# A change to a kernel

A Trainium2 kernel in raw Bass. Each change is traced through the code before it is run; then its result is given, and at the end why.

## The inputs

From the reference program:

~~~python
kernel_name = 'mk_cond_seq_d4_seqx_r4_5aba22'
~~~

The reference program's inputs, by name, type and shape:

~~~text
x: float32 [8, 256, 256]
cond_1024: float32 [8, 256]
L0_cond_W_ada: float32 [256, 1536]
L0_cond_b_ada: float32 [1536]
L0_cond_Wq: float32 [256, 256]
L0_cond_bq: float32 [256]
L0_cond_Wk: float32 [256, 256]
L0_cond_bk: float32 [256]
L0_cond_Wv: float32 [256, 256]
L0_cond_bv: float32 [256]
L0_cond_Wo: float32 [256, 256]
L0_cond_bo: float32 [256]
L0_cond_W1: float32 [256, 1024]
L0_cond_b1: float32 [1024]
L0_cond_W2: float32 [1024, 256]
L0_cond_b2: float32 [256]
L1_cond_Wqkv: float32 [256, 768]
L1_cond_Wproj: float32 [256, 256]
L1_cond_bproj: float32 [256]
L1_cond_W1: float32 [256, 1024]
L1_cond_b1: float32 [1024]
L1_cond_W2: float32 [1024, 256]
L1_cond_b2: float32 [256]
L1_cond_g1: float32 [256]
L1_cond_be1: float32 [256]
L1_cond_g2: float32 [256]
L1_cond_be2: float32 [256]
L1_cond_Wada: float32 [256, 1536]
L1_cond_bada: float32 [1536]
L2_cond_ln_g: float32 [256]
L2_cond_ln_b: float32 [256]
L2_cond_Wg: float32 [256, 256]
L2_cond_bg: float32 [256]
L2_cond_Wb: float32 [256, 256]
L2_cond_bb: float32 [256]
L2_cond_Wqkv: float32 [768, 256]
L2_cond_bqkv: float32 [768]
L2_cond_Wp: float32 [256, 256]
L2_cond_bp: float32 [256]
L2_cond_W1: float32 [1024, 256]
L2_cond_b1: float32 [1024]
L2_cond_W2: float32 [256, 1024]
L2_cond_b2: float32 [256]
L3_cond_Wqkv: float32 [256, 768]
L3_cond_bqkv: float32 [768]
L3_cond_Wproj: float32 [256, 256]
L3_cond_bproj: float32 [256]
L3_cond_W1: float32 [256, 1024]
L3_cond_b1: float32 [1024]
L3_cond_W2: float32 [1024, 256]
L3_cond_b2: float32 [256]
L3_cond_Wt: float32 [256, 1536]
L3_cond_bt: float32 [1536]
L3_cond_g1: float32 [256]
L3_cond_be1: float32 [256]
L3_cond_g2: float32 [256]
L3_cond_be2: float32 [256]
~~~

## The kernel

This version passes the check below. Parts that the changes do not touch are left out, as marked.

~~~python
from contextlib import ExitStack
import numpy as np
import concourse.bass as bass
from concourse import mybir
P = 128
B, N, D, H, FF = 8, 256, 256, 16, 1024
HD = D // H
T = N // P
KT = D // P
FT = FF // P
PAIRS = H // 2
GROUPS = 4
LAYERS = 4
STEPS = LAYERS * B
HAS_MLP = (True, True, False, True)
CAUSAL = (False, True, False, False)
QKV_BIAS = (True, False, True, True)
SCORE_SCALE = (HD ** -0.5, HD ** -0.5, 1.0, HD ** -0.5)
EPS = 1e-5
MASKED = -1e30
KB = 3 * 2 * HD
KM = KB + 2
# ... lines 23 to 25 left out
ALU = mybir.AluOpType
ACT = mybir.ActivationFunctionType
AX = mybir.AxisListType
VECS = {}
# ... lines 30 to 37 left out
NVEC = sum(c for _, c in VECS.values())
O_QKV, O_O = 0, KT * 3 * D
O_1 = O_O + KT * D
O_2 = O_1 + KT * FF
WCOLS = O_2 + FT * D
ADA = 6 * D
NROW = 5
NPAR = 4
class Step:
    def __init__(self, off, reg=None):
        self.off, self.reg = off, reg
        self.layer, self.par = off // B, off % 2
    def back(self, n):
        return Step(self.off - n, self.reg)
    def ahead(self, n):
        return Step(self.off + n, self.reg)
    @property
    def exists(self):
        return self.reg is not None or 0 <= self.off < STEPS
    @property
    def seq(self):
        b = self.off % B
        return b if self.reg is None else self.reg + b
    @property
    def wrapped_seq(self):
        return self.seq if self.reg is None else (self.reg + self.off % B) % B
    def _value(self, first, per, c):
        value = first * per + c
        if self.reg is None:
            return value
        assert value > 0
        return self.reg * per + value
    def count(self, per, c):
        return self._value(self.off, per, c)
    def mlp(self, per, c):
        return self._value(self.off - (B if self.layer > 2 else 0), per, c)
def cond_seq_blocks(nc, x, cond_t, vecs, rows, ada, weights, out):
    par_dram = nc.dram_tensor("par_dram", (LAYERS, B, NPAR, D), F32).ap()
    qk_dram = nc.dram_tensor("qk_dram", (2, 4, 2 * HD, PAIRS, N), F32).ap()
    with ExitStack() as ctx:
        def sb(name, shape, dt=F32):
            return ctx.enter_context(nc.sbuf_tensor(name, shape, dt))
        def sem(name):
            return ctx.enter_context(nc.semaphore(name))
# ... lines 82 to 98 left out
        xn2 = sb("xn2", [P, T, D])
        ht1 = sb("ht1", [P, KT, N])
        ht2 = sb("ht2", [P, KT, N])
# ... lines 102 to 111 left out
        hid = sb("hid", [P, FT, N])
# ... lines 113 to 125 left out
        dense = [ctx.enter_context(nc.psum_tensor(f"dense{i}", [P, 512], F32)) for i in range(2)]
        s_bank = [ctx.enter_context(nc.psum_tensor(f"s_bank{i}", [P, 512], F32)) for i in range(2)]
        st_bank = [ctx.enter_context(nc.psum_tensor(f"st_bank{i}", [P, 512], F32)) for i in range(2)]
        o_bank = [ctx.enter_context(nc.psum_tensor(f"o_bank{i}", [P, 512], F32)) for i in range(2)]
# ... lines 130 to 132 left out
        consts, cleared, stacks_filled = sem("consts"), sem("cleared"), sem("stacks_filled")
# ... lines 134 to 138 left out
        ln2_stats, ln2_mv, ln2_veps, ln2_rstd, xn2_done = (
            sem(n) for n in ("ln2_stats", "ln2_mv", "ln2_veps", "ln2_rstd", "xn2_done"))
        ht1_ps, ht1_sb, q_ps, k_ps, v_ps = (sem(n) for n in ("ht1_ps", "ht1_sb", "q_ps", "k_ps", "v_ps"))
        q_hi_sb, q_lo_sb, k_hi_sb, k_lo_sb, v_sb = (
            sem(n) for n in ("q_hi_sb", "q_lo_sb", "k_hi_sb", "k_lo_sb", "v_sb"))
        qk_spill, stack_ld = sem("qk_spill"), sem("stack_ld")
        s_ps, s_max, max_hi, max_lo, max_ps, max_sb, max_ld = (
# ... lines 146 to 150 left out
        mod1_now, mod2_now = sem("mod1_now"), sem("mod2_now")
        ht2_ps, ht2_sb, w1_ps, gelu_sb, w2_ps, prod2, xg2, x2_done = (
            sem(n) for n in ("ht2_ps", "ht2_sb", "w1_ps", "gelu_sb", "w2_ps", "prod2", "xg2", "x2_done"))
        out_st = sem("out_st")
        def col(l, name, i):
            c = VECS[l, name][0] + i
            return vec[:, c:c + 1]
        def w_qkv(l, kt, c0, c1):
            return w_sb[l % 2][:, O_QKV + kt * 3 * D + c0:O_QKV + kt * 3 * D + c1]
        def w_o(l, kt):
            return w_sb[l % 2][:, O_O + kt * D:O_O + (kt + 1) * D]
        def w_1(l, kt, j):
            return w_sb[l % 2][:, O_1 + kt * FF + j * P:O_1 + kt * FF + (j + 1) * P]
        def w_2(l, j):
            return w_sb[l % 2][:, O_2 + j * D:O_2 + (j + 1) * D]
        def wait(eng, s, value):
            if not isinstance(value, int) or value > 0:
                eng.wait_ge(s, value)
        def run_steps(eng, step, boundary):
            for l in range(LAYERS):
                step(Step(l * B))
                boundary(l)
                first = 1 if 0 < l < LAYERS - 1 else 3
                for b in range(1, first):
                    step(Step(l * B + b))
                with eng.Fori(0, B - 1 - first, 2) as r:
                    r = nc.s_assert_within(r, 0, B - 3 - first, skip_runtime_bounds_check_because="the loop's last value")
                    step(Step(l * B + first, r))
                    step(Step(l * B + first + 1, r))
                step(Step(l * B + B - 1))
        def split3(ap):
            return ap.rearrange("p (a n) -> p a n", a=2)
        block = ctx.enter_context(nc.Block())
        @block.sync
        def _(sp):
# ... lines 186 to 194 left out
            def store_rows(l):
                sp.wait_ge(mod_done, l + 1)
                sp.dma_start(par_dram[l], row_out[:]).then_inc(par_st, 16)
            def next_modulation(l):
                if l < LAYERS:
                    sp.wait_ge(mod_done, l)
                    n = 1 if l == 2 else 3
                    sp.dma_start(ada_sb[:, :, 0:n * 2 * D], ada[l]).then_inc(ada_ld, 16)
                    sp.dma_start(row_in[:], rows[l].partition_broadcast(B)).then_inc(row_ld, 16)
            def spill_and_stack(a):
                for part, tile, ready in ((0, q_hi, q_hi_sb), (1, q_lo, q_lo_sb), (2, k_hi, k_hi_sb), (3, k_lo, k_lo_sb)):
                    wait(sp, ready, a.count(1, 1))
                    dst = qk_dram[a.par, part].rearrange("r (t j) n -> j r t n", j=4)
                    sp.dma_start(dst, tile[:]).then_inc(qk_spill, 16)
                wait(sp, qk_spill, a.count(64, 64))
                for quad, part in enumerate((0, 0, 1)):
                    for e in range(2):
                        r0 = quad * 2 * HD + e * HD
                        src = qk_dram[a.par, part, e * HD:(e + 1) * HD]
                        dst = q_stack[a.par][r0:r0 + HD].rearrange("r (p e) n -> r p e n", e=2)[:, :, e, :]
                        sp.dma_start(dst, src).then_inc(stack_ld, 16)
                for quad, part in enumerate((2, 3, 2)):
                    r0 = quad * 2 * HD
                    sp.dma_start(k_stack[a.par][r0:r0 + 2 * HD], qk_dram[a.par, part]).then_inc(stack_ld, 16)
            def max_rows(g, half):
                wait(sp, max_sb, g.count(2, half + 1))
                h0 = half * H // 2
                for part in range(2):
                    dst = q_stack[g.par][KB + part:KB + part + 1, h0:h0 + H // 2, :]
                    src = max_t[half][part * H // 2:(part + 1) * H // 2, :]
                    sp.dma_start(dst, src).then_inc(max_ld, 16)
            def step(g):
                a, done = g.ahead(1), g.back(2)
                max_rows(g, 0)
                sp.wait_ge(par_st, 16 * (g.layer + 1))
                src = par_dram[g.layer].rearrange("b r d -> b (r d)")[bass.ds(g.seq, 1) if g.reg is not None else slice(g.seq, g.seq + 1)]
                sp.dma_start(par_sb[g.par][:].rearrange("p r d -> p (r d)"),
                             src.rearrange("b n -> (b n)").partition_broadcast(P)).then_inc(par_ld, 16)
                if done.exists and done.layer == LAYERS - 1:
                    store(done)
                if a.exists:
                    spill_and_stack(a)
                max_rows(g, 1)
            def store(c):
                b = c.seq
                if c.reg is None:
                    sp.dma_start(out[b].rearrange("(t p) d -> p t d", p=P), x_sb[:, b]).then_inc(out_st, 16)
                else:
                    dst = out[bass.ds(b, 1)].rearrange("b (t p) d -> p (b t) d", p=P)
                    sp.dma_start(dst, x_sb[:, bass.ds(b, 1)].rearrange("p b t d -> p (b t) d")).then_inc(out_st, 16)
            def boundary(l):
                if l + 1 < LAYERS:
                    wait(sp, x2_done, Step(l * B - 1).count(1, 1))
                    wait(sp, proj_ps, Step(l * B - 1).count(1, 1))
                    sp.wait_ge(mod_done, l + 1)
                    n = O_1 if l + 1 == 2 else WCOLS
                    sp.dma_start(w_sb[(l + 1) % 2][:, 0:n], weights[l + 1]).then_inc(w_ld[l + 1], 16)
                    store_rows(l + 1)
                    next_modulation(l + 2)
            store_rows(0)
            next_modulation(1)
            sp.wait_ge(stacks_filled, 6)
            spill_and_stack(Step(0))
            run_steps(sp, step, boundary)
            for i in (Step(STEPS - 2), Step(STEPS - 1)):
                sp.wait_ge(x2_done, i.count(1, 1))
                store(i)
            sp.wait_ge(out_st, 16 * B)
        @block.gpsimd
        def _(pool):
            nc.gpsimd.memset(ident[:], 0.0).then_inc(cleared, 1)
            nc.gpsimd.memset(ident_b[:], 0.0).then_inc(cleared, 1)
# ... lines 267 to 279 left out
            def power(i, which, mv_s, veps_s, rstd_s):
                wait(pool, mv_s, i.count(1, 1))
                nc.gpsimd.tensor_tensor(veps[:, which, :], mv[:, which, :, 1], eps_c[:], ALU.add).then_inc(veps_s, 1)
                wait(pool, veps_s, i.count(1, 1))
                nc.gpsimd.tensor_tensor(rstd[:, which, :], veps[:, which, :], half_c[:], ALU.pow).then_inc(rstd_s, 1)
            def addend(c, which, s):
                sl = x_sb[:, bass.ds(c.seq, 1)] if c.reg is not None else x_sb[:, c.seq:c.seq + 1]
                row = 2 * which + 1
                nc.gpsimd.tensor_tensor(xg[which][:], sl[:, 0], par_sb[c.par][:, row:row + 1, :].to_broadcast([P, T, D]),
                                        ALU.add).then_inc(s, 1)
            def pick(i, norm, s):
                m = mod[:, i.layer, norm]
                src = m[:, :, :, bass.ds(i.seq, 1)] if i.reg is not None else m[:, :, :, i.seq:i.seq + 1]
                nc.gpsimd.tensor_copy(mod_now[:, norm], src).then_inc(s, 1)
            def step(g):
                c, a, n = g.back(1), g.ahead(1), g.ahead(2)
                if a.exists:
                    if g.off == 0:
                        pool.wait_ge(ht1_sb, 1)
                    pool.wait_ge(mod_done, a.layer + 1)
                    pick(a, 0, mod1_now)
                if c.exists:
                    power(c, 1, ln2_mv, ln2_veps, ln2_rstd)
                    if c.layer != 2:
                        pick(c, 1, mod2_now)
                    addend(c, 1, xg2)
                wait(pool, par_ld, g.count(16, 16))
                if n.exists:
                    power(n, 0, ln1_mv, ln1_veps, ln1_rstd)
                addend(g, 0, xg1)
            power(Step(0), 0, ln1_mv, ln1_veps, ln1_rstd)
            pool.wait_ge(mod_done, 1)
            pick(Step(0), 0, mod1_now)
            power(Step(1), 0, ln1_mv, ln1_veps, ln1_rstd)
            run_steps(pool, step, lambda l: None)
            last = Step(STEPS - 1)
            power(last, 1, ln2_mv, ln2_veps, ln2_rstd)
            pick(last, 1, mod2_now)
            addend(last, 1, xg2)
        @block.scalar
        def _(act):
            act.wait_ge(cond_ld, 16)
            nc.scalar.activation(silu_t[:], cond_sb[:], ACT.Exp, scale=-1.0).then_inc(silu_exp, 1)
            def hi_parts(a):
                l = a.layer
                for which, ps, bank, dst, done in (("bq", q_ps, 0, q_hi, q_hi_sb), ("bk", k_ps, 1, k_hi, k_hi_sb)):
                    wait(act, qk_spill, a.count(64, 0))
                    wait(act, ps, a.count(1, 1))
                    src = split3(dense[bank][:])
                    if QKV_BIAS[l]:
                        for t in range(KT):
                            ins = nc.scalar.activation(dst[:, t].bitcast(F32R), src[:, t], ACT.Identity,
                                                       bias=col(l, which, t))
                    else:
                        ins = nc.scalar.activation(dst[:].bitcast(F32R), src, ACT.Identity)
                    ins.then_inc(done, 1)
            def value_copy(a):
                wait(act, v_ps, a.count(1, 1))
                wait(act, o_ps, a.count(4, 4 - 2 * 4))
                if a.off < 2:
                    act.wait_ge(stacks_filled, 6)
                src = dense[0][:].rearrange("p (t h d) -> p t h d", t=T, h=H)
                nc.scalar.activation(v_aug[a.par][:, :, :, 0:HD], src, ACT.Copy).then_inc(v_sb, 1)
            def modulate(i, norm, bank, ready, v, dst, done):
                wait(act, ready, v)
                src = split3(bank[:])
                m = mod_now[:, norm]
                for t in range(KT):
                    ins = nc.scalar.activation(dst[:, t], src[:, t], ACT.Identity, scale=m[:, 0, t], bias=m[:, 1, t])
                ins.then_inc(done, 1)
            def modulate1(a):
                wait(act, v_ps, a.count(1, 0))
                wait(act, mod1_now, a.count(1, 1))
                modulate(a, 0, o_bank[1], ht1_ps, a.count(1, 1), ht1, ht1_sb)
            def modulate2(c):
                wait(act, w1_ps, c.mlp(4, 0))
                wait(act, mod2_now, c.mlp(1, 1))
                modulate(c, 1, o_bank[1], ht2_ps, c.mlp(1, 1), ht2, ht2_sb)
            def ao_transposed(c):
                l = c.layer
                wait(act, aot_ps, c.count(1, 1))
                wait(act, proj_ps, c.count(1, 0))
                src = split3(o_bank[0][:])
                for t in range(KT):
                    dst = ao_t[:, t]
                    if l == 1:
                        ins = nc.scalar.activation(dst, src[:, t], ACT.Identity)
                    elif l == 2:
                        ins = nc.scalar.activation(dst, src[:, t], ACT.Identity, scale=D ** -0.5, bias=bv_scaled[:, t:t + 1])
                    else:
                        ins = nc.scalar.activation(dst, src[:, t], ACT.Identity, bias=col(l, "bv", t))
                ins.then_inc(aot_sb, 1)
            def gelus(c):
                l = c.layer
                wait(act, w2_ps, c.mlp(1, 0))
                for i in range(FT // 2):
                    wait(act, w1_ps, c.mlp(4, i + 1))
                    src = split3(dense[(i + 1) % 2][:])
                    for k in range(2):
                        ins = nc.scalar.activation(hid[:, 2 * i + k], src[:, k], ACT.Gelu, bias=col(l, "b1", 2 * i + k))
                    ins.then_inc(gelu_sb, 1)
            def exps(g):
                l = g.layer
                for p in range(PAIRS):
                    if p % 2 == 0:
                        wait(act, o_ps, g.count(4, p // 2 - 1) if p >= 4 else g.count(4, p // 2 + 3 - 4))
                    for kt in range(T):
                        wait(act, st_ps, g.count(16, 2 * p + kt + 1))
                        q0 = P if CAUSAL[l] and kt else 0
                        src = split3(st_bank[kt][:])[:, :, q0:N]
                        nc.scalar.activation(probs[p % 4][:, kt, :, q0:N], src, ACT.Exp,
                                             scale=SCORE_SCALE[l]).then_inc(p_sb, 1)
            def step(g):
                c, a = g.back(1), g.ahead(1)
                mlp = c.exists and HAS_MLP[c.layer]
                if a.exists:
                    modulate1(a)
                    hi_parts(a)
                if mlp:
                    modulate2(c)
                if a.exists:
                    value_copy(a)
                if mlp:
                    gelus(c)
                exps(g)
                ao_transposed(g)
# ... lines 406 to 408 left out
            act.wait_ge(silu_exp, 2)
            first = Step(0)
            modulate1(first)
            hi_parts(first)
            value_copy(first)
            run_steps(act, step, lambda l: None)
            modulate2(Step(STEPS - 1))
            gelus(Step(STEPS - 1))
        @block.vector
        def _(dve):
# ... lines 419 to 422 left out
            dve.wait_ge(silu_exp, 1)
            nc.vector.tensor_scalar(silu_t[:], silu_t[:], 1.0, None, ALU.add).then_inc(silu_chain, 1)
            dve.wait_ge(silu_chain, 1)
            nc.vector.reciprocal(silu_t[:], silu_t[:]).then_inc(silu_chain, 1)
# ... lines 427 to 429 left out
            def link(ins):
                chained[0] += 1
                ins.then_inc(mod_chain, 1)
                dve.wait_ge(mod_chain, chained[0])
            def modulation(l):
# ... lines 435 to 437 left out
                if l > 0:
                    dve.wait_ge(par_st, 16 * l)
                cols = dense[1][:, 0:64].rearrange("p (c b) -> p c b", b=B)
                if l == 2:
                    for t in range(KT):
# ... lines 443 to 479 left out
            def x_of(i):
                return x_sb[:, bass.ds(i.wrapped_seq, 1)][:, 0] if i.reg is not None else x_sb[:, i.seq]
            def norm_stats(i, which, s):
                for t in range(T):
                    ins = nc.vector.bn_stats(stats[:, which, t], x_of(i)[:, t])
                ins.then_inc(s, 1)
            def norm_mv(which, s):
                for t in range(T):
                    ins = nc.vector.bn_aggr(mv[:, which, t], stats[:, which, t])
                ins.then_inc(s, 1)
            def normalize(i, which, rstd_s, dst, s):
                wait(dve, rstd_s, i.count(1, 1))
                for t in range(T):
                    ins = nc.vector.tensor_scalar(dst[:, t], x_of(i)[:, t], mv[:, which, t, 0:1], rstd[:, which, t:t + 1],
                                                  ALU.subtract, ALU.mult)
                ins.then_inc(s, 1)
            def ln1_a(i):
                if i.layer == 0:
                    for q in range(3):
                        if q <= min(i.off, 2):
                            dve.wait_ge(x_ld[q], 32 if q == 2 else 16)
                norm_stats(i, 0, ln1_stats)
            def ln1_c(i):
                wait(dve, ht1_ps, i.count(1, 0))
                normalize(i, 0, ln1_rstd, xn1, xn1_done)
            def score_max(g, j):
                p, qt = j // 2, j % 2
                wait(dve, s_ps, g.count(16, j + 1))
                bank = s_bank[(j + (j >= 8)) % 2]
                k1 = P if CAUSAL[g.layer] and qt == 0 else N
                nc.vector.tensor_reduce(neg_max[:, qt, 2 * p:2 * p + 2], split3(bank[:])[:, :, 0:k1], AX.X, ALU.max,
                                        negate=True).then_inc(s_max, 1)
            def max_split(g, half):
                h0 = half * H // 2
                hi = max_parts[:, half, :, 0]
                lo = max_parts[:, half, :, 1]
                src = neg_max[:, :, h0:h0 + H // 2]
                wait(dve, max_ps, g.count(2, half + 1 - 2))
                wait(dve, s_max, g.count(16, 8 * half + 8))
                nc.vector.tensor_copy(hi.bitcast(F32R), src).then_inc(max_hi, 1)
                wait(dve, max_hi, g.count(2, half + 1))
                nc.vector.tensor_tensor(lo.bitcast(F32R), src, hi, ALU.subtract).then_inc(max_lo, 1)
            def max_copy(g, half):
                wait(dve, max_ps, g.count(2, half + 1))
                wait(dve, max_ld, g.count(64, 32 * half + 32 - 64))
                nc.vector.tensor_copy(max_t[half][:], s_bank[half % 2][0:H, 0:N]).then_inc(max_sb, 1)
            def lo_part(a, which, bank, ready, hi, dst, s):
                l = a.layer
                wait(dve, qk_spill, a.count(64, 0))
                wait(dve, ready, a.count(1, 1))
                src = split3(dense[bank][:])
                if QKV_BIAS[l]:
                    for t in range(KT):
                        ins = nc.vector.scalar_tensor_tensor(dst[:, t].bitcast(F32R), src[:, t], col(l, which, t), hi[:, t],
                                                             ALU.add, ALU.subtract)
                else:
                    ins = nc.vector.tensor_tensor(dst[:].bitcast(F32R), src, hi[:], ALU.subtract)
                ins.then_inc(s, 1)
            def times_gate(c, src, row, s):
                for t in range(T):
                    ins = nc.vector.tensor_tensor(prod[:, t], src[:, t], par_sb[c.par][:, row], ALU.mult)
                ins.then_inc(s, 1)
            def residual(c, src, which, ready, s):
                wait(dve, ready, c.count(1, 1))
                nc.vector.tensor_tensor(x_of(c), src, xg[which][:], ALU.add).then_inc(s, 1)
            def first_residual(c):
                wait(dve, proj_ps, c.count(1, 1))
                wait(dve, par_ld, c.count(16, 16))
                if c.layer == 2:
                    residual(c, split3(o_bank[0][:]), 0, xg1, x1_done)
                else:
                    times_gate(c, split3(o_bank[0][:]), 0, prod1)
                    wait(dve, prod1, c.mlp(1, 1))
                    residual(c, prod[:], 0, xg1, x1_done)
            def second_residual(c):
                if c.layer == 2:
                    wait(dve, xn2_done, c.count(1, 1))
                    times_gate(c, xn2, 2, prod2)
                else:
                    wait(dve, w2_ps, c.mlp(1, 1))
                    times_gate(c, split3(dense[1][:]), 2, prod2)
                wait(dve, prod2, c.count(1, 1))
                residual(c, prod[:], 1, xg2, x2_done)
            def out_copy(g, q):
                wait(dve, o_ps, g.count(4, q + 1))
                wait(dve, ot_ps, g.count(4, q + 1 - 2))
                nc.vector.tensor_copy(o_sb[q % 2][:], o_bank[q % 2][:, 0:N]).then_inc(o_copy, 1)
            def out_norm(g, q):
                wait(dve, ot_ps, g.count(4, q + 1))
                o4 = o_bank[q % 2][:, N:2 * N].rearrange("p (t h d) -> p t h d", t=T, h=4)
                wait(dve, ao_sb, g.count(4, q))
                nc.vector.reciprocal(rec[:], o4[:, :, :, HD]).then_inc(rec_sb, 1)
                wait(dve, rec_sb, g.count(4, q + 1))
                if q == 0:
                    wait(dve, aot_ps, g.count(1, 0))
                dst = ao[:, :, 4 * HD * q:4 * HD * (q + 1)].rearrange("p t (h d) -> p t h d", h=4)
                nc.vector.tensor_tensor(dst, o4[:, :, :, 0:HD],
                                        rec[:].unsqueeze(3).to_broadcast([P, T, 4, HD]), ALU.mult).then_inc(ao_sb, 1)
            def step(g):
                c, a, n = g.back(1), g.ahead(1), g.ahead(2)
                mlp = c.exists and HAS_MLP[c.layer]
                score_max(g, 0)
                score_max(g, 1)
                score_max(g, 2)
                if c.exists:
                    first_residual(c)
                    wait(dve, x1_done, c.count(1, 1))
                score_max(g, 3)
                if c.exists:
                    norm_stats(c, 1, ln2_stats)
                    wait(dve, ln2_stats, c.count(1, 1))
                score_max(g, 4)
                if c.exists:
                    norm_mv(1, ln2_mv)
                if a.exists:
                    lo_part(a, "bq", 0, q_hi_sb, q_hi, q_lo, q_lo_sb)
                if c.exists:
                    if mlp:
                        wait(dve, ht2_ps, c.mlp(1, 0))
                    normalize(c, 1, ln2_rstd, xn2, xn2_done)
                score_max(g, 5)
                if a.exists:
                    lo_part(a, "bk", 1, k_hi_sb, k_hi, k_lo, k_lo_sb)
                score_max(g, 6)
                score_max(g, 7)
                max_split(g, 0)
                max_copy(g, 0)
                for j in range(8, 16):
                    score_max(g, j)
                max_split(g, 1)
                max_copy(g, 1)
                out_copy(g, 0)
                if n.exists:
                    ln1_a(n)
                    wait(dve, ln1_stats, n.count(1, 1))
                out_copy(g, 1)
                if n.exists:
                    norm_mv(0, ln1_mv)
                out_norm(g, 0)
                if n.exists:
                    ln1_c(n)
                out_norm(g, 1)
                out_copy(g, 2)
                out_norm(g, 2)
                out_copy(g, 3)
                out_norm(g, 3)
                if c.exists:
                    second_residual(c)
            def boundary(l):
                if l + 1 < LAYERS:
                    modulation(l + 1)
            first = Step(0)
            for i in (first, Step(1)):
                if i.off == 1:
                    modulation(0)
                    dve.wait_ge(ht1_ps, 1)
                ln1_a(i)
                dve.wait_ge(ln1_stats, i.off + 1)
                norm_mv(0, ln1_mv)
                ln1_c(i)
            lo_part(first, "bq", 0, q_hi_sb, q_hi, q_lo, q_lo_sb)
            lo_part(first, "bk", 1, k_hi_sb, k_hi, k_lo, k_lo_sb)
            run_steps(dve, step, boundary)
            last = Step(STEPS - 1)
            dve.wait_ge(x2_done, last.count(1, 0))
            first_residual(last)
# ... lines 646 to 648 left out
            norm_mv(1, ln2_mv)
            normalize(last, 1, ln2_rstd, xn2, xn2_done)
            second_residual(last)
        @block.tensor
        def _(pe):
            mm, tr = nc.tensor.matmul, nc.tensor.transpose
            def modulation(l):
                pe.wait_ge(ada_ld, 16 * (l + 1))
# ... lines 657 to 660 left out
                for i, ch in enumerate(chunks):
                    for kt in range(KT):
                        ins = mm(dense[1][:, i * B:(i + 1) * B], ada_cols(l, kt, ch * P, (ch + 1) * P), cs[:, kt],
                                 start=kt == 0, stop=kt == KT - 1)
                ins.then_inc(mod_ps, 1)
                for i, ch in enumerate((0, 1) if l == 2 else (2, 5)):
                    for kt in range(KT):
                        ins = mm(dense[0][0:B, i * D:(i + 1) * D], cs[:, kt], ada_cols(l, kt, ch * D, (ch + 1) * D),
                                 start=kt == 0, stop=kt == KT - 1)
                ins.then_inc(mod_ps, 1)
            def ada_cols(l, kt, c0, c1):
                return ada_sb[:, kt, c0:c1]
            def transposed(bank, src, ready):
                for t in range(T):
                    for kt in range(KT):
                        ins = tr(bank[:, kt * N + t * P:kt * N + (t + 1) * P], src[:, t, kt * P:(kt + 1) * P], ident[:])
                ins.then_inc(ready, 1)
            def ht1_t(a):
                wait(pe, xn1_done, a.count(1, 1))
                wait(pe, ao_sb, a.count(4, 4 - 2 * 4))
                transposed(o_bank[1], xn1, ht1_ps)
            def q_product(a):
                pe.wait_ge(w_ld[a.layer], 16)
                wait(pe, ht1_sb, a.count(1, 1))
                wait(pe, v_sb, a.count(1, 0))
                qk_product(a, 0, 0, q_ps)
            def qk_product(a, which, bank, ready):
                for t in range(KT):
                    for kt in range(KT):
                        c0 = which * D + t * P
                        ins = mm(dense[bank][:, t * N:(t + 1) * N], w_qkv(a.layer, kt, c0, c0 + P), ht1[:, kt],
                                 start=kt == 0, stop=kt == KT - 1)
                ins.then_inc(ready, 1)
            def k_product(a):
                c = a.back(2)
                wait(pe, k_lo_sb, a.count(1, 0))
                if c.off > 0 or c.reg is not None:
                    wait(pe, prod2, c.count(1, 0))
                qk_product(a, 1, 1, k_ps)
            def v_product(a, t):
                if t == 0:
                    wait(pe, q_lo_sb, a.count(1, 1))
                for kt in range(KT):
                    ins = mm(dense[0][:, t * D:(t + 1) * D], ht1[:, kt, t * P:(t + 1) * P],
                             w_qkv(a.layer, kt, 2 * D, 3 * D), start=kt == 0, stop=kt == KT - 1)
                if t == T - 1:
                    ins.then_inc(v_ps, 1)
            def ao_turn(g):
                wait(pe, ao_sb, g.count(4, 4))
                transposed(o_bank[0], ao, aot_ps)
            def projection(c, t):
                if t == 0:
                    wait(pe, aot_sb, c.count(1, 1))
                for kt in range(KT):
                    ins = mm(o_bank[0][:, t * D:(t + 1) * D], ao_t[:, kt, t * P:(t + 1) * P], w_o(c.layer, kt),
                             start=kt == 0, stop=kt == KT - 1)
                if t == T - 1:
                    ins.then_inc(proj_ps, 1)
            def ht2_t(c, a):
                wait(pe, xn2_done, c.count(1, 1))
                if a is not None and a.exists:
                    wait(pe, ht1_sb, a.count(1, 1))
                transposed(o_bank[1], xn2, ht2_ps)
            def mlp_up(c, a, i, k):
                if k == 0:
                    if i == 0:
                        wait(pe, ht2_sb, c.mlp(1, 1))
                        if a is not None and a.exists:
                            wait(pe, k_lo_sb, a.count(1, 1))
                    elif i == 1:
                        if a is not None and a.exists:
                            wait(pe, v_sb, a.count(1, 1))
                    else:
                        wait(pe, gelu_sb, c.mlp(4, i - 1))
                for kt in range(KT):
                    ins = mm(dense[(i + 1) % 2][:, k * N:(k + 1) * N], w_1(c.layer, kt, 2 * i + k), ht2[:, kt],
                             start=kt == 0, stop=kt == KT - 1)
                if k == 1:
                    ins.then_inc(w1_ps, 1)
            def mlp_down(c, lo, hi):
                for i in range(lo, hi):
                    t, j = i // FT, i % FT
                    if i == 0:
                        wait(pe, gelu_sb, c.mlp(4, 3))
                    if i == 6:
                        wait(pe, gelu_sb, c.mlp(4, 4))
                    ins = mm(dense[1][:, t * D:(t + 1) * D], hid[:, j, t * P:(t + 1) * P], w_2(c.layer, j),
                             start=j == 0, stop=j == FT - 1)
                    if i == T * FT - 1:
                        ins.then_inc(w2_ps, 1)
            def score(g, *tiles):
                for j in tiles:
                    p, qt = j // 2, j % 2
                    pos = j + (j >= 8)
                    if j == 0:
                        wait(pe, stack_ld, g.count(144, 144))
                        wait(pe, s_max, g.count(16, 0))
                    elif j == 1:
                        wait(pe, max_sb, g.count(2, 0))
                    elif j == 9:
                        wait(pe, max_sb, g.count(2, 1))
                    elif j == 8:
                        wait(pe, s_max, g.count(16, 8))
                    else:
                        wait(pe, s_max, g.count(16, j - 1))
                    bank = s_bank[pos % 2]
                    causal = CAUSAL[g.layer]
                    k1 = P if causal and qt == 0 else N
                    for e in range(2):
                        ins = mm(bank[:, e * N:e * N + k1],
                                 q_stack[g.par][0:KB, 2 * p + e, qt * P:(qt + 1) * P].bitcast(F32R),
                                 k_stack[g.par][0:KB, p, 0:k1].bitcast(F32R), start=True, stop=not causal)
                        if causal:
                            ins = mm(bank[:, e * N + k1 - P:e * N + k1], ident_b[:], mask_q[:, 0], start=False, stop=True)
                    ins.then_inc(s_ps, 1)
            def max_turn(g, half):
                wait(pe, max_lo, g.count(2, half + 1))
                wait(pe, s_max, g.count(16, 7 if half == 0 else 16))
                for qt in range(T):
                    ins = tr(s_bank[half % 2][0:H, qt * P:(qt + 1) * P],
                             max_parts[:, half, qt].rearrange("p a h -> p (a h)"), ident[:])
                ins.then_inc(max_ps, 1)
            def score_t(g, *pairs):
                for p in pairs:
                    if p == 0:
                        wait(pe, max_ld, g.count(64, 32))
                    if p == PAIRS // 2:
                        wait(pe, max_ld, g.count(64, 64))
                    for kt in range(T):
                        wait(pe, p_sb, g.count(16, 2 * p + kt - 1))
                        causal = CAUSAL[g.layer]
                        q0 = P if causal and kt else 0
                        bank = split3(st_bank[kt][:])
                        ins = mm(bank[:, :, q0:N], k_stack[g.par][0:KM, p, kt * P:(kt + 1) * P].bitcast(F32R),
                                 q_stack[g.par][0:KM, 2 * p:2 * p + 2, q0:N].bitcast(F32R), start=True, stop=not causal)
                        if causal:
                            ins = mm(bank[:, :, kt * P:(kt + 1) * P], ident_b[:], mask_k[:], start=False, stop=True)
                        ins.then_inc(st_ps, 1)
            def values(g, q):
                wait(pe, v_sb, g.count(1, 1))
                if q == 0 and g.off > 0:
                    wait(pe, x1_done, g.count(1, 0))
                elif q == 1:
                    if g.ahead(1).exists:
                        wait(pe, ht1_sb, g.count(1, 2))
                    if g.off > 0 and HAS_MLP[g.back(1).layer]:
                        wait(pe, ht2_sb, g.back(1).mlp(1, 1))
                elif q > 1:
                    wait(pe, ao_sb, g.count(4, q - 1))
                wait(pe, p_sb, g.count(16, 4 * q + 4))
                for kt in range(T):
                    q0 = P if CAUSAL[g.layer] and kt else 0
                    for j in range(4):
                        pr = probs[(2 * q + j // 2) % 4]
                        ins = mm(o_bank[q % 2][32 * j:32 * j + 32, q0:N], v_aug[g.par][:, kt, 4 * q + j, :],
                                 pr[:, kt, j % 2, q0:N], start=kt == 0, stop=kt == T - 1)
                ins.then_inc(o_ps, 1)
            def out_turn(g, q):
                wait(pe, o_copy, g.count(4, q + 1))
                for t in range(T):
                    ins = tr(o_bank[q % 2][:, N + t * P:N + (t + 1) * P], o_sb[q % 2][:, t * P:(t + 1) * P], ident[:])
                ins.then_inc(ot_ps, 1)
            def step(g):
                c, a = g.back(1), g.ahead(1)
                mlp = c.exists and HAS_MLP[c.layer]
                def up(i, k):
                    if mlp:
                        mlp_up(c, a, i, k)
                def down(lo, hi):
                    if mlp:
                        mlp_down(c, lo, hi)
                if a.exists:
                    ht1_t(a)
                score(g, 0, 1)
                if c.exists:
                    projection(c, 0)
                score(g, 2)
                if c.exists:
                    projection(c, 1)
                if a.exists:
                    q_product(a)
                score(g, 3)
                if a.exists:
                    k_product(a)
                score(g, 4, 5)
                if a.exists:
                    v_product(a, 0)
                if mlp:
                    ht2_t(c, a)
                if a.exists:
                    v_product(a, 1)
                score(g, 6, 7)
                up(0, 0)
                score(g, 8)
                max_turn(g, 0)
                up(0, 1)
                score(g, 9)
                up(1, 0)
                score(g, 10)
                up(1, 1)
                score(g, 11)
                up(2, 0)
                score(g, 12)
                up(2, 1)
                score(g, 13)
                up(3, 0)
                score(g, 14)
                up(3, 1)
                score_t(g, 0)
                score(g, 15)
                down(0, 4)
                max_turn(g, 1)
                down(4, 5)
                score_t(g, 1)
                down(5, 7)
                score_t(g, 2)
                values(g, 0)
                score_t(g, 3)
                down(7, 8)
                out_turn(g, 0)
                score_t(g, 4)
                values(g, 1)
                score_t(g, 5)
                down(8, 9)
                out_turn(g, 1)
                score_t(g, 6)
                values(g, 2)
                score_t(g, 7)
                down(9, 10)
                out_turn(g, 2)
                down(10, 11)
                values(g, 3)
                down(11, 12)
                out_turn(g, 3)
                down(12, 14)
                ao_turn(g)
                down(14, 16)
            def boundary(l):
                if l + 1 < LAYERS:
                    wait(pe, prod2, Step(l * B - 1).count(1, 1))
                    pe.wait_ge(v_sb, l * B + 2)
                    pe.wait_ge(k_lo_sb, l * B + 2)
                    if l and HAS_MLP[l - 1]:
                        pe.wait_ge(gelu_sb, Step(l * B - 1).mlp(4, 4))
                    modulation(l + 1)
                    pe.wait_ge(mod_done, l + 2)
            pe.wait_ge(consts, 6)
            modulation(0)
            pe.wait_ge(mod_done, 1)
            first = Step(0)
            ht1_t(first)
            q_product(first)
            k_product(first)
            for t in range(T):
                v_product(first, t)
            run_steps(pe, step, boundary)
            last = Step(STEPS - 1)
            for t in range(T):
                projection(last, t)
            ht2_t(last, None)
            for i in range(FT // 2):
                for k in range(2):
                    mlp_up(last, None, i, k)
            mlp_down(last, 0, T * FT)
def _pack(inputs):
    g = {k: np.asarray(v) for k, v in inputs.items()}
    def tiles(w):
        return w.reshape(-1, P, w.shape[1]).transpose(1, 0, 2)
    def L(l, name):
        return g[f"L{l}_cond_{name}"]
# ... lines 931 to 938 left out
    ada = [L(0, "W_ada"), L(1, "Wada"), np.concatenate([L(2, "Wg").T, L(2, "Wb").T], 1), L(3, "Wt")]
    biases = (L(0, "b_ada"), L(1, "bada"), None, L(3, "bt"))
    vec = {
        (0, "ada"): biases[0], (0, "bq"): L(0, "bq"), (0, "bk"): L(0, "bk"), (0, "bv"): L(0, "bv"), (0, "b1"): L(0, "b1"),
# ... lines 943 to 966 left out
def kernel(**inputs):
    import concourse.bacc as _bacc
    from concourse.bass_utils import run_bass_kernel_spmd as _run
    nc = _bacc.Bacc("TRN2", target_bir_lowering=False, num_devices=1)
    arrays = _pack(inputs)
    t = {k: nc.dram_tensor(k, a.shape, mybir.dt.from_np(a.dtype), kind="ExternalInput").ap() for k, a in arrays.items()}
    out = nc.dram_tensor("out", (B, N, D), F32, kind="ExternalOutput").ap()
    cond_seq_blocks(nc, t["x"], t["cond_t"], t["vecs"], t["rows"], [t[f"ada{l}"] for l in range(LAYERS)],
                    [t[f"w{l}"] for l in range(LAYERS)], out)
    return _run(nc, [arrays], core_ids=[0]).results[0]["out"]
~~~

## The check

Each version is built for the chip and then run in the instruction-level simulator with its race detector on. The run must end, and the outputs must be finite and agree with the reference within bounds. A version can fail by a data race, a semaphore race, a deadlock, NaN or inf, wrong values, a read of memory that it has not written, or a refusal by the build. The simulator fills memory that was never written with NaN and refuses most reads of bytes that still belong to an earlier tile. The race detector takes semaphore waits and drains, with what follows from them, as order. Queue order serves between TensorE's matmuls and transposes, except in the row-tile case below; on another engine it does not order a compute instruction's write after an earlier compute instruction's read, whatever the distance. It also counts as data races, when nothing orders them, two engines on one PSUM bank and 32-partition quadrant, reads included; two matmuls from different row tiles of one tiling mode into one bank and quadrant; and two Pool instructions in which different Q7 cores both read or both write the same 16 partitions, the cores being counted from each operand's start partition. A wait on an engine's compute instruction covers its earlier compute instructions. Most reads of SBUF or PSUM bytes last written under another tensor's name are refused, padding included.

## Change 1, to the kernel above

~~~diff
--- before.py
+++ after.py
@@ -201,11 +201,12 @@
                     n = 1 if l == 2 else 3
                     sp.dma_start(ada_sb[:, :, 0:n * 2 * D], ada[l]).then_inc(ada_ld, 16)
                     sp.dma_start(row_in[:], rows[l].partition_broadcast(B)).then_inc(row_ld, 16)
-            def spill_and_stack(a):
+            def spill(a):
                 for part, tile, ready in ((0, q_hi, q_hi_sb), (1, q_lo, q_lo_sb), (2, k_hi, k_hi_sb), (3, k_lo, k_lo_sb)):
                     wait(sp, ready, a.count(1, 1))
                     dst = qk_dram[a.par, part].rearrange("r (t j) n -> j r t n", j=4)
                     sp.dma_start(dst, tile[:]).then_inc(qk_spill, 16)
+            def stack(a):
                 wait(sp, qk_spill, a.count(64, 64))
                 for quad, part in enumerate((0, 0, 1)):
                     for e in range(2):
@@ -225,6 +226,8 @@
                     sp.dma_start(dst, src).then_inc(max_ld, 16)
             def step(g):
                 a, done = g.ahead(1), g.back(2)
+                if a.exists:
+                    spill(a)
                 max_rows(g, 0)
                 sp.wait_ge(par_st, 16 * (g.layer + 1))
                 src = par_dram[g.layer].rearrange("b r d -> b (r d)")[bass.ds(g.seq, 1) if g.reg is not None else slice(g.seq, g.seq + 1)]
@@ -232,9 +235,9 @@
                              src.rearrange("b n -> (b n)").partition_broadcast(P)).then_inc(par_ld, 16)
                 if done.exists and done.layer == LAYERS - 1:
                     store(done)
-                if a.exists:
-                    spill_and_stack(a)
                 max_rows(g, 1)
+                if a.exists:
+                    stack(a)
             def store(c):
                 b = c.seq
                 if c.reg is None:
@@ -254,7 +257,8 @@
             store_rows(0)
             next_modulation(1)
             sp.wait_ge(stacks_filled, 6)
-            spill_and_stack(Step(0))
+            spill(Step(0))
+            stack(Step(0))
             run_steps(sp, step, boundary)
             for i in (Step(STEPS - 2), Step(STEPS - 1)):
                 sp.wait_ge(x2_done, i.count(1, 1))
@@ -338,7 +342,7 @@
                 wait(act, o_ps, a.count(4, 4 - 2 * 4))
                 if a.off < 2:
                     act.wait_ge(stacks_filled, 6)
-                src = dense[0][:].rearrange("p (t h d) -> p t h d", t=T, h=H)
+                src = o_bank[1][:].rearrange("p (t h d) -> p t h d", t=T, h=H)
                 nc.scalar.activation(v_aug[a.par][:, :, :, 0:HD], src, ACT.Copy).then_inc(v_sb, 1)
             def modulate(i, norm, bank, ready, v, dst, done):
                 wait(act, ready, v)
@@ -354,7 +358,7 @@
             def modulate2(c):
                 wait(act, w1_ps, c.mlp(4, 0))
                 wait(act, mod2_now, c.mlp(1, 1))
-                modulate(c, 1, o_bank[1], ht2_ps, c.mlp(1, 1), ht2, ht2_sb)
+                modulate(c, 1, o_bank[0], ht2_ps, c.mlp(1, 1), ht2, ht2_sb)
             def ao_transposed(c):
                 l = c.layer
                 wait(act, aot_ps, c.count(1, 1))
@@ -374,7 +378,7 @@
                 wait(act, w2_ps, c.mlp(1, 0))
                 for i in range(FT // 2):
                     wait(act, w1_ps, c.mlp(4, i + 1))
-                    src = split3(dense[(i + 1) % 2][:])
+                    src = split3(dense[i % 2][:])
                     for k in range(2):
                         ins = nc.scalar.activation(hid[:, 2 * i + k], src[:, k], ACT.Gelu, bias=col(l, "b1", 2 * i + k))
                     ins.then_inc(gelu_sb, 1)
@@ -557,7 +561,7 @@
                     times_gate(c, xn2, 2, prod2)
                 else:
                     wait(dve, w2_ps, c.mlp(1, 1))
-                    times_gate(c, split3(dense[1][:]), 2, prod2)
+                    times_gate(c, split3(dense[0][:]), 2, prod2)
                 wait(dve, prod2, c.count(1, 1))
                 residual(c, prod[:], 1, xg2, x2_done)
             def out_copy(g, q):
@@ -682,7 +686,10 @@
             def q_product(a):
                 pe.wait_ge(w_ld[a.layer], 16)
                 wait(pe, ht1_sb, a.count(1, 1))
-                wait(pe, v_sb, a.count(1, 0))
+                wait(pe, q_lo_sb, a.count(1, 0))
+                c = a.back(2)
+                if c.off > 0 or c.reg is not None:
+                    wait(pe, prod2, c.count(1, 0))
                 qk_product(a, 0, 0, q_ps)
             def qk_product(a, which, bank, ready):
                 for t in range(KT):
@@ -692,16 +699,11 @@
                                  start=kt == 0, stop=kt == KT - 1)
                 ins.then_inc(ready, 1)
             def k_product(a):
-                c = a.back(2)
                 wait(pe, k_lo_sb, a.count(1, 0))
-                if c.off > 0 or c.reg is not None:
-                    wait(pe, prod2, c.count(1, 0))
                 qk_product(a, 1, 1, k_ps)
             def v_product(a, t):
-                if t == 0:
-                    wait(pe, q_lo_sb, a.count(1, 1))
                 for kt in range(KT):
-                    ins = mm(dense[0][:, t * D:(t + 1) * D], ht1[:, kt, t * P:(t + 1) * P],
+                    ins = mm(o_bank[1][:, t * D:(t + 1) * D], ht1[:, kt, t * P:(t + 1) * P],
                              w_qkv(a.layer, kt, 2 * D, 3 * D), start=kt == 0, stop=kt == KT - 1)
                 if t == T - 1:
                     ins.then_inc(v_ps, 1)
@@ -718,22 +720,20 @@
                     ins.then_inc(proj_ps, 1)
             def ht2_t(c, a):
                 wait(pe, xn2_done, c.count(1, 1))
-                if a is not None and a.exists:
-                    wait(pe, ht1_sb, a.count(1, 1))
-                transposed(o_bank[1], xn2, ht2_ps)
+                transposed(o_bank[0], xn2, ht2_ps)
             def mlp_up(c, a, i, k):
                 if k == 0:
                     if i == 0:
                         wait(pe, ht2_sb, c.mlp(1, 1))
                         if a is not None and a.exists:
-                            wait(pe, k_lo_sb, a.count(1, 1))
+                            wait(pe, q_lo_sb, a.count(1, 1))
                     elif i == 1:
                         if a is not None and a.exists:
-                            wait(pe, v_sb, a.count(1, 1))
+                            wait(pe, k_lo_sb, a.count(1, 1))
                     else:
                         wait(pe, gelu_sb, c.mlp(4, i - 1))
                 for kt in range(KT):
-                    ins = mm(dense[(i + 1) % 2][:, k * N:(k + 1) * N], w_1(c.layer, kt, 2 * i + k), ht2[:, kt],
+                    ins = mm(dense[i % 2][:, k * N:(k + 1) * N], w_1(c.layer, kt, 2 * i + k), ht2[:, kt],
                              start=kt == 0, stop=kt == KT - 1)
                 if k == 1:
                     ins.then_inc(w1_ps, 1)
@@ -744,7 +744,7 @@
                         wait(pe, gelu_sb, c.mlp(4, 3))
                     if i == 6:
                         wait(pe, gelu_sb, c.mlp(4, 4))
-                    ins = mm(dense[1][:, t * D:(t + 1) * D], hid[:, j, t * P:(t + 1) * P], w_2(c.layer, j),
+                    ins = mm(dense[0][:, t * D:(t + 1) * D], hid[:, j, t * P:(t + 1) * P], w_2(c.layer, j),
                              start=j == 0, stop=j == FT - 1)
                     if i == T * FT - 1:
                         ins.then_inc(w2_ps, 1)
@@ -797,14 +797,15 @@
                             ins = mm(bank[:, :, kt * P:(kt + 1) * P], ident_b[:], mask_k[:], start=False, stop=True)
                         ins.then_inc(st_ps, 1)
             def values(g, q):
-                wait(pe, v_sb, g.count(1, 1))
+                if q == 0:
+                    wait(pe, v_sb, g.count(1, 1))
                 if q == 0 and g.off > 0:
                     wait(pe, x1_done, g.count(1, 0))
+                    if HAS_MLP[g.back(1).layer]:
+                        wait(pe, ht2_sb, g.back(1).mlp(1, 1))
                 elif q == 1:
                     if g.ahead(1).exists:
-                        wait(pe, ht1_sb, g.count(1, 2))
-                    if g.off > 0 and HAS_MLP[g.back(1).layer]:
-                        wait(pe, ht2_sb, g.back(1).mlp(1, 1))
+                        wait(pe, v_sb, g.count(1, 2))
                 elif q > 1:
                     wait(pe, ao_sb, g.count(4, q - 1))
                 wait(pe, p_sb, g.count(16, 4 * q + 4))
@@ -842,33 +843,35 @@
                 score(g, 3)
                 if a.exists:
                     k_product(a)
-                score(g, 4, 5)
+                score(g, 4)
                 if a.exists:
                     v_product(a, 0)
+                    v_product(a, 1)
+                score(g, 5)
                 if mlp:
                     ht2_t(c, a)
-                if a.exists:
-                    v_product(a, 1)
-                score(g, 6, 7)
+                score(g, 6)
                 up(0, 0)
+                score(g, 7)
+                up(0, 1)
                 score(g, 8)
+                up(1, 0)
                 max_turn(g, 0)
-                up(0, 1)
                 score(g, 9)
-                up(1, 0)
+                up(1, 1)
                 score(g, 10)
-                up(1, 1)
+                up(2, 0)
                 score(g, 11)
-                up(2, 0)
+                up(2, 1)
                 score(g, 12)
-                up(2, 1)
+                up(3, 0)
                 score(g, 13)
-                up(3, 0)
+                up(3, 1)
                 score(g, 14)
-                up(3, 1)
+                down(0, 1)
+                score(g, 15)
                 score_t(g, 0)
-                score(g, 15)
-                down(0, 4)
+                down(1, 4)
                 max_turn(g, 1)
                 down(4, 5)
                 score_t(g, 1)
@@ -890,11 +893,10 @@
                 out_turn(g, 2)
                 down(10, 11)
                 values(g, 3)
-                down(11, 12)
+                down(11, 13)
                 out_turn(g, 3)
-                down(12, 14)
+                down(13, 16)
                 ao_turn(g)
-                down(14, 16)
             def boundary(l):
                 if l + 1 < LAYERS:
                     wait(pe, prod2, Step(l * B - 1).count(1, 1))
~~~

### Trace

1. The diff, hunk by hunk:
 - SP: `spill_and_stack` splits into `spill` (qk_dram, `qk_spill`) and `stack` (q_stack/k_stack, `stack_ld`). `spill(a)` moves ahead of `max_rows(g, 0)`, `stack(a)` behind `max_rows(g, 1)`; the prologue calls both.
 - ACT: `value_copy` reads o_bank[1] instead of dense[0]; `modulate2` reads o_bank[0]; `gelus` reads dense[i % 2].
 - DVE: `second_residual` reads dense[0].
 - PE `q_product`: the `v_sb` wait goes, `q_lo_sb` and `prod2` waits come. `k_product` loses `prod2`.
 - PE `v_product`: writes o_bank[1], loses its `q_lo_sb` wait.
 - PE `ht2_t`: writes o_bank[0], loses the `ht1_sb` wait.
 - PE `mlp_up`: dense[i % 2], waits on `q_lo_sb` then `k_lo_sb`. `mlp_down`: dense[0].
 - PE `values`: `v_sb` waited at q 0 only; `ht2_sb` moves to q 0; q 1 waits `v_sb` g.count(1, 2) instead of `ht1_sb`.
 - PE `step`: new interleaving of scores, v, ht2, up and down.

2. SP order. In step g, `spill(a)` waits for `k_lo_sb` g+2. DVE reaches that `lo_part` before `max_split(g, 0)`, and needs from SP only transfers of earlier steps there. PE's `k_product(a)` follows `score(g, 3)`, which needs `stack_ld` 144(g+1), issued in step g-1. So SP does not block its own producers. `stack(a)` waits for all 64(g+2) of `qk_spill`, full increments. The Trainium skill's DMA page says only the full count means the data has landed; here the count includes all four spills. Reuse of qk_dram[a.par] by step a is behind the loads of g-1: `k_lo_sb` g+2 follows PE scores that waited for `stack_ld` of g, a later total count. No cycle here.

3. dense[0]. Does `q_product(a)` overwrite something still read? Its readers within a step are q hi/lo, gelu and `second_residual`. At step g = 5, a = 6: `q_lo_sb` ≥ 6 covers q of step 5 (ACT hi precedes through `q_hi_sb`). `c = a.back(2)` is 4, so `prod2` ≥ 4 covers steps 0..3, and step 3 is what `down` wrote in step 4. Gelu i = 2 is covered by `gelu_sb` 3 in `mlp_down`. Ordered.

4. dense[1]. `mlp_up` i = 1 waits `k_lo_sb` g+2; i = 3 waits `gelu_sb` count 2, the gelu of i = 1. `k_product` of the next step follows `down` i = 6, which waited for `gelu_sb` 4. `mlp_down` i = 0 waits for gelu 3, so dense[0] from i = 2 is read by then; hid blocks 6 and 7 are used from i = 6, behind gelu 4. Ordered.

5. Boundary modulation writes both dense banks. `k_lo_sb` l*B+2 covers q_lo as well, since DVE issues q_lo earlier and a wait covers earlier instructions. `prod2` l*B and `gelu_sb` cover the rest. Partly left out: modulation's own body.

6. o_bank[0] for ht2. `xn2_done` of c comes after `x1_done` of c on DVE, which read the projection; `values(g, 0)` waits `x1_done` and `ht2_sb` before overwriting. For c in layer 2, ht2 is skipped and `x1_done` alone guards it. Ordered.

7. o_bank[1] for v, steady state. `v_product(a)` follows `q_product(a)`, which waited `ht1_sb` g+2, so `modulate1(a)` has read the bank. `values(g, 1)` waits `v_sb` g+2 before overwriting it: `value_copy(a)` is done. Next step's `ht1_t` comes behind that on PE. For step 5: `values(5, 1)` waits `v_sb` 7, then `ht1_t(7)` in step 6 writes. Does that chain cover the first trip too?

8. First trip. The PE prologue runs `ht1_t(first)`, `q_product(first)`, `k_product(first)`, then `v_product(first, 0)` and `v_product(first, 1)` into o_bank[1], incrementing `v_ps` to 1. The next PE work is `step(Step(0))`, with a = Step(1), whose first call is `ht1_t(a)`: `wait(pe, xn1_done, a.count(1, 1))` is `xn1_done` ≥ 2, and `wait(pe, ao_sb, a.count(4, 4 - 2 * 4))` is 4·1 − 4 = 0, skipped by the helper's `value > 0`. Then `transposed(o_bank[1], xn1, ht1_ps)` writes all 512 columns, all partitions. No `values` call and no `boundary` has run, so no `v_sb` wait has either.

9. Does `xn1_done` 2 imply `value_copy(first)`? On DVE the second increment comes from `ln1_c(Step(1))` in the prologue: it waits `ht1_ps` 1 and `ln1_rstd` 2. `ln1_rstd` comes from Pool's `power(Step(1), ...)`, behind `ln1_mv` 2 and `pick(Step(0))`, itself behind `mod_done` 1. DVE's `lo_part(first, ...)` calls come after this normalize. Neither chain contains `v_sb`, `v_ps` or the ACT instruction. Modulation's body is partly unseen, but PE already waits `mod_done` 1 before `ht1_t(first)`, so that value cannot depend on v.

10. Other side: ACT runs `modulate1(first)`, `hi_parts(first)`, then `value_copy(first)`, which waits `v_ps` 1 and `stacks_filled` 6 and reads `o_bank[1][:]`. It starts only after the PE v product, exactly when PE is free to start `ht1_t(Step(1))`. Could `q_product` of step 1 rescue it? It sits after `ht1_t` on PE. The old code kept v in dense[0], where `q_product` of step 1 waited `v_sb` 1; that wait left, and nothing took its place for o_bank[1]. So the PE write and the ACT read of the same bank and all four quadrants are unordered. The Trainium skill's PSUM page says the hardware does not arbitrate such an overlap and raises PSUM_COLLISION.

11. Remaining: the tail's `ht2_t(last, None)` follows `projection(last)` in o_bank[0] and waits `xn2_done` of the last step, after `x1_done`; closed. Deadlock: `values(g, 1)` wants `value_copy(a)`, on ACT before `gelus` and `exps(g)`, whose inputs are issued earlier on PE; closed. At the last step `g.ahead(1).exists` is false, so no v wait; nothing to protect.

12. Weighing: buffers and counts hold in the steady state, and no cycle appears. The prologue leaves `ht1_t(Step(1))` against `value_copy(Step(0))` on o_bank[1] with no semaphore between. Possible wrong V values follow from the same overlap, but the race is met first, at the start of the kernel. Forecast: a data race in PSUM.

Verdict before the run: it fails with a data race (chance of passing: 4 in 100).

### Result

The version failed with a data race.

~~~text
PsumBankConflict: PSUM bank conflict (core 0): Activation READ(o_bank1) and the earlier PE WRITE(o_bank1) both use PSUM bank 7, partitions 0-31, and nothing orders them: the earlier instruction is PE instruction #40 and engine Activation is only synchronized with PE instructions through #36.
Prior Instruction I-6609 :  PE Matmult out=[dt.float32@o_bank1_set+384:[[512, 128], [1, 128]]] in=[dt.float32@ident_set:[[128, 128], [1, 128]], dt.float32@xn1_set+384:[[512, 128], [1, 128]]] start_tensor_calc=True stop_tensor_calc=True is_transpose=True tile_size=(128, 128) tile_position=(0, 0)  update:S[ht1_ps]++1
Current Instruction I-1386 : ACT Activation wait:S[stacks_filled]>=6 out=[dt.float32@v_aug0_set:[[1024, 128], [32, 32], [1, 16]]] in=[dt.float32@o_bank1_set:[[512, 128], [1, 512]], 0, 1, 0] func=ActivationFunctionType.Copy  update:S[v_sb]++1
~~~

## Trying a fix

Step 10 of the trace found it: PE #40, which increments `ht1_ps`, is the last transpose of `ht1_t(Step(1))`, while `value_copy(first)` on Activation, ordered only through PE #36, reads bank 7. `ht1_t` must wait for the previous step's `v_sb`, before its first write.

~~~diff
--- before.py
+++ after.py
@@ -683,4 +683,5 @@
                 wait(pe, xn1_done, a.count(1, 1))
                 wait(pe, ao_sb, a.count(4, 4 - 2 * 4))
+                wait(pe, v_sb, a.count(1, 0))
                 transposed(o_bank[1], xn1, ht1_ps)
             def q_product(a):
~~~

For Step(1) the wait is `v_sb` ≥ 1, so `value_copy(first)` has read `o_bank[1]` before the transposes. For Step(0) it is 0 and skipped. Later `values(g, 1)` has already waited for the same count. The copy needs `v_ps` 1, issued earlier on PE, and `stacks_filled`, whose producers are left out but likely independent of step 1. The other reused banks recount cleanly; a fault in unprinted lines remains the main risk. Chance of passing: 91 in 100.

The patched version passed the check.

The pass confirms that the wait closes the reported conflict and that no other race or deadlock showed in the simulator; the patched version was not run on a chip. The patch cures the fault and keeps the change. It gives up only the possible overlap of `value_copy(first)` with the transposes of `ht1_t(Step(1))`. The forecast's view of the producers of `stacks_filled` was a guess at left-out lines.

## Why change 1 failed

The rule that decides the case is that two engines on one PSUM bank and quadrant need order between them, reads included. The check states it, and so does the Trainium skill's PSUM page. By that page a real overlap also spoils reads, and a transpose landing first would replace V, so a chip can be harmed (not run).

Before the change V lay in `dense[0]`, where `wait(pe, v_sb, a.count(1, 0))` in `q_product` protected it.

The trace in hindsight. Steps 8 to 10 decided it, and they hold.

Step 2 is incomplete. It closes the reuse of `qk_dram` with `k_lo_sb`, but the first spill is gated by `q_hi_sb` g+2. That also suffices, since `q_product(a)` follows `score(g, 0)`, which waited for `stack_ld` 144(g+1).

Steps 5 and 9 touch the partly left-out modulation; step 9 argues around it with `mod_done` 1. The pass of the patched version supports steps 2 to 7 and 11 in the simulator only.

To carry over. When a result moves to another PSUM bank, see that the next writer of the new bank is ordered after the result's reader, by a wait of its own or by an earlier one on its engine, and check that writer from the prologue's first trip, where steady-state waits have not yet run.
